# A change to a kernel

A Trainium2 kernel in Tile for eight cores. Each change is traced through the code before it is run; then its result is given, and at the end why.

## The kernel

This version passes the check below. Parts that the changes do not touch are left out, as marked.

~~~python
from contextlib import ExitStack
import numpy as np
import ml_dtypes
import concourse.bass as bass
import concourse.tile as tile
from concourse import mybir
from concourse.kernels.custom_comms.mesh import (
    tile_mesh_allgather_device,
    tile_mesh_alltoall_device,
)
F32 = mybir.dt.float32
BF16 = mybir.dt.bfloat16
FP16 = mybir.dt.float16
I32 = mybir.dt.int32
U32 = mybir.dt.uint32
AF = mybir.ActivationFunctionType
OP = mybir.AluOpType
AX = mybir.AxisListType
PSUM = bass.MemoryType.PSUM
DRAM = bass.MemoryType.DRAM
GROUPS = [list(range(8))]
N, D, H, DH = 2048, 512, 16, 32
E, I0, HID, CAP = 8, 384, 2048, 512
EPS = 1e-5
VW = 528
NACT = 12
# ... lines 27 to 35 left out
def _consts():
# ... lines 37 to 45 left out
    for cb in range(4):
# ... lines 47 to 57 left out
    ix = np.zeros((128, 16, 3))
# ... lines 59 to 69 left out
    return np.concatenate(arrs, axis=1).astype(ml_dtypes.bfloat16), off
def kernel(tc, ins, outs, dbg=None):
# ... lines 72 to 83 left out
    with (
# ... lines 85 to 90 left out
        tc.tile_pool(name="dr", bufs=1, space=DRAM) as dr,
    ):
        x0 = res.tile([128, 2, D], BF16, name="x0")
        nc.sync.dma_start(out=x0[:], in_=ins["x"][:, :].rearrange("(a p) f -> p a f", p=128))
        cp = cst.tile([128, carr.shape[1]], BF16, name="cp")
        nc.scalar.dma_start(out=cp[:], in_=cdram[:, :])
        def C(k):
            o, n = coff[k]
# ... lines 99 to 106 stand in the diff
        nc.sync.dma_start(out=adjR[:], in_=ins["adj"][bass.ds(pid * 256, 256), :].rearrange("(a p) n -> p a n", p=128))
        wout = w0.tile([128, 4, D], BF16, name="wout")
        bout = cst.tile([1, D], BF16, name="bout")
        adjC = w0.tile([128, 16, 256], BF16, name="adjC")
        gw = cst.tile([128, 4, E], BF16, name="gw")
        wr = cst.tile([128, 4, E], BF16, name="wr")
        br = cst.tile([128, E], BF16, name="br")
        wg, wu, wd = [], [], []
        wm = moe_w.enter_context(tc.sbuf_pool(name="wm", bufs=1, side="right"))
        for e in range(E):
            wg.append(wm.tile([128, 4, I0], BF16, name=f"wg{e}"))
            wu.append(wm.tile([128, 4, I0], BF16, name=f"wu{e}"))
            wd.append(wm.tile([128, 3, D], BF16, name=f"wd{e}"))
# ... lines 120 to 122 left out
        zero = cst.tile([128, 1024], BF16, name="zero")
        part = [dr.tile([N, 256], BF16, name=f"part{hf}") for hf in range(2)]
        gate_ = cst.tile([1, 2], BF16, name="gate_")
        def late_loads(after):
            with tc.manual_schedule(engines={mybir.EngineType.SP}):
# ... lines 128 to 138 left out
                nc.sync.dma_start(out=b1r[:], in_=ins["L1_ffn_b1"][0].rearrange("(h p) -> h p", p=128))
                nc.sync.dma_start(out=b2b[:], in_=ins["L1_ffn_b2"][0:1, :].to_broadcast([128, D]))
                nc.sync.dma_start(out=ohe[:], in_=eye[bass.ds(pid, 1), :].rearrange("o (p e) -> (o p) e", p=128))
                for hf in range(2):
                    nc.sync.dma_start(
                        out=part[hf][:].rearrange("(g p a) f -> p g (a f)", p=128, a=4),
                        in_=zero[:].rearrange("p (o f) -> p o f", o=1).to_broadcast([128, 4, 1024]),
# ... lines 146 to 156 stand in the diff
                self.st = sm.tile([128, 2, chunks, 6], F32, name=f"ln_st{chunks}")
                self.mv = sm.tile([128, 2, 2], F32, name="ln_mv")
                self.rs = sm.tile([128, 2], F32, name="ln_rs")
            def stats(self, a, c, src):
                nc.vector.bn_stats(out=self.st[:, a, c, :], in_=src)
            def finish(self, a, post=None):
                nc.vector.bn_aggr(out=self.mv[:, a, :], in_=self.st[:, a, :, :].rearrange("p c s -> p (c s)"))
                ve = sm.tile([128, 1], F32, name="ln_ve", bufs=4)
                nc.vector.tensor_scalar(out=ve[:], in0=self.mv[:, a, 1:2], scalar1=EPS, scalar2=None, op0=OP.add)
                nc.gpsimd.tensor_tensor(out=self.rs[:, a : a + 1], in0=ve[:], in1=mhalf[:, 0:1], op=OP.pow)
                if post is not None:
                    nc.gpsimd.tensor_tensor(out=self.rs[:, a : a + 1], in0=self.rs[:, a : a + 1], in1=post, op=OP.mult)
            def apply(self, a, src, dst):
                nc.vector.tensor_scalar(
                    out=dst, in0=src, scalar1=self.mv[:, a, 0:1], scalar2=self.rs[:, a : a + 1], op0=OP.subtract, op1=OP.mult,
                )
        def transpose_rows(src, dst, a, psp, on_act):
            pt = psp.tile([128, 4, 128], BF16, name="tp", bufs=2)
            for k in range(4):
                nc.tensor.transpose(out=pt[:, k, :], in_=src[:, k * 128 : (k + 1) * 128], identity=ident)
            if on_act:
                nc.scalar.copy(out=dst[:, :, a * 128 : (a + 1) * 128], in_=pt[:])
# ... lines 179 to 201 stand in the diff
                nc.tensor.matmul(w[:], lhsT=zero[:, 0:128], rhs=zero[:, 0:512], start=True, stop=True)
        x1 = res.tile([128, 2, D], F32, name="x1")
        x2 = res.tile([128, 2, D], F32, name="x2")
        x3 = res.tile([128, 2, D], F32, name="x3")
# ... lines 206 to 212 stand in the diff
        with tc.sbuf_pool(name="ga", bufs=1) as ga, tc.sbuf_pool(name="gq", bufs=2) as gq:
            Vall = ga.tile([128, 8, 2 * VW], BF16, name="Vall")
            FT = ga.tile([128, 8, 256], BF16, name="FT")
            R = ga.tile([128, 4, 256], BF16, name="R")
            with tc.psum_pool(name="p0", bufs=1) as p0:
                xn = ga.tile([128, 2, D], BF16, name="xn")
                xnT = ga.tile([128, 4, 256], BF16, name="xnT")
                ln = Norm(1)
# ... lines 221 to 226 stand in the diff
                nc.vector.tensor_copy(out=acs[:], in_=ac[:, 0:2])
                A1 = ga.tile([128, 4, 128], BF16, name="A1")
                A2 = ga.tile([128, 4, 128], BF16, name="A2")
                mA = C("mA").rearrange("p (k c) -> p k c", k=4)
                mDf = ga.tile([128, 4], F32, name="mDf")
                for a in range(2):
                    ln.apply(a, x0[:, a, :], xn[:, a, :])
# ... lines 234 to 238 left out
                seqT = ga.tile([128, 4, 256], BF16, name="seqT")
                for cb in range(4):
                    ps = p0.tile([128, 256], F32, name="sT", bufs=2)
                    for k in range(4):
                        nc.tensor.matmul(ps[:], lhsT=wseq[:, k, cb * 128 : (cb + 1) * 128], rhs=xnT[:, k, :], start=(k == 0), stop=(k == 3))
                    if cb % 2:
                        nc.scalar.copy(out=seqT[:, cb, :], in_=ps[:])
                    else:
# ... lines 247 to 262 stand in the diff
                    s2 = p0.tile([128, 16], F32, name="small", bufs=1)
                    for cb in range(4):
                        nc.tensor.matmul(s2[:], lhsT=seqT[:, cb, sl], rhs=A2[:, cb, 0:16], start=(cb == 0), stop=(cb == 3))
                    nc.scalar.activation(out=es[:, a, :], in_=s2[:], func=AF.Exp, scale=0.2)
                    if a == 1:
                        sq = p0.tile([128, D], F32, name="sq", bufs=2)
                        for k in range(4):
                            nc.tensor.matmul(sq[:], lhsT=xnT[:, k, sl], rhs=wseq[:, k, :], start=(k == 0), stop=(k == 3))
                        sqs.append(sq)
                    v = pay[:, a, :].rearrange("p (h c) -> p h c", h=H)
                    nc.vector.tensor_tensor(
                        out=v[:, :, 0:32], in0=sqs[a][:].rearrange("p (h c) -> p h c", h=H),
                        in1=es[:, a, :].rearrange("p (h o) -> p h o", o=1).to_broadcast([128, H, DH]), op=OP.mult,
                    )
                    nc.vector.tensor_copy(out=v[:, :, 32:33], in_=es[:, a, :].rearrange("p (h o) -> p h o", o=1))
# ... lines 278 to 283 stand in the diff
                    nc.tensor.matmul(s1[:], lhsT=A1[:, cb, :], rhs=seqT[:, cb, :], start=(cb == 0), stop=(cb == 3))
                EE = ga.tile([128, 256], BF16, name="EE")
                nc.scalar.activation(out=EE[:], in_=s1[:], func=AF.Exp, scale=0.8)
# ... lines 287 to 304 stand in the diff
            with (
                tc.psum_pool(name="pa", bufs=1) as pa, tc.psum_pool(name="pz", bufs=2) as pz,
            ):
                accM = [pa.tile([128, 15 * 33], F32, name=f"accM{ib}") for ib in range(2)]
                accC = pa.tile([128, 2, 33], F32, name="accC")
                def acc(ib, h):
                    return accC[:, ib, :] if h == 15 else accM[ib][:, h * 33 : h * 33 + 33]
                def zmm(dst, m, b):
                    g, sl = m % 4, 2 * (m // 4)
                    nc.tensor.matmul(
                        dst, lhsT=FTb[32 * g : 32 * g + 32, b, :],
                        rhs=R[32 * g : 32 * g + 32, sl : sl + 2, :].rearrange("p h i -> p (h i)"), start=True, stop=True,
                    )
                def attn(Q, b, heads):
                    for ib in range(2):
                        for h in heads:
                            nc.tensor.matmul(
                                acc(ib, h), lhsT=Q[:, h, ib * 128 : (ib + 1) * 128], rhs=Vb[:, b, h * 33 : h * 33 + 33],
                                start=False, stop=(b == 15), skip_group_check=True,
                            )
                def plain(b):
                    for ib in range(2):
                        nc.tensor.matmul(
# ... lines 328 to 338 stand in the diff
                        T = gq.tile([128, NACT, 256], BF16, name="T")
                        Q = gq.tile([128, H, 256], BF16, name="Q")
                    for t in range(3):
                        if b < 16:
                            z = pz.tile([128, 4, 256], F32, name="z")
                            zf = z[:].rearrange("p h i -> p (h i)")
                            zmm(zf[:, 0:512], 2 * t, b)
                            zmm(zf[:, 512:1024], 2 * t + 1, b)
                            if t != 1:
                                c = t // 2
# ... lines 349 to 375 stand in the diff
                    v = accM[ib][:].rearrange("p (h c) -> p h c", h=15)
                    nc.vector.reciprocal(out=rc[:, 0:15], in_=v[:, :, 32])
                    nc.vector.reciprocal(out=rc[:, 15:16], in_=accC[:, ib, 32:33])
                    nc.vector.tensor_tensor(
                        out=hid[:, ib, 0:480].rearrange("p (h c) -> p h c", h=15), in0=v[:, :, 0:32],
                        in1=rc[:, 0:15].rearrange("p (h o) -> p h o", o=1).to_broadcast([128, 15, 32]), op=OP.mult,
                    )
                    nc.vector.tensor_scalar(out=hid[:, ib, 480:512], in0=accC[:, ib, 0:32], scalar1=rc[:, 15:16], scalar2=None, op0=OP.mult)
            dump("hid", hid[:])
            with tc.psum_pool(name="p1", bufs=1) as p1:
                hT = ga.tile([128, 4, 256], BF16, name="hT")
# ... lines 387 to 397 stand in the diff
                    nc.scalar.activation(out=ex, in_=o[:], func=AF.Exp)
                    nc.vector.scalar_tensor_tensor(out=ex, in0=ex, scalar=1.0, in1=xm1[:, a, :], op0=OP.min, op1=OP.add)
# ... lines 400 to 405 stand in the diff
        dump("x1", x1[:])
        w1 = late.enter_context(tc.sbuf_pool(name="w1", bufs=1))
        W1 = w1.tile([128, 4, HID], BF16, name="W1")
# ... lines 409 to 429 stand in the diff
                            y = p4.tile([128, D], F32, name="y")
                            for ic in range(3):
                                nc.tensor.matmul(y[:], lhsT=aT[:, ic, a * 128 : (a + 1) * 128], rhs=wd[e][:, ic, :], start=(ic == 0), stop=(ic == 2))
                            src = x1 if e == 0 else x2
                            nc.vector.scalar_tensor_tensor(out=x2[:, a, :], in0=y[:], scalar=cw[:, a, e : e + 1], in1=src[:, a, :], op0=OP.mult, op1=OP.add)
                    for e in range(E):
                        aT = mq.tile([128, 3, 256], BF16, name="aT")
                        for ic in range(3):
                            gu = p3.tile([128, 2, 256], F32, name="gu")
                            cs = slice(ic * 128, (ic + 1) * 128)
# ... lines 440 to 446 left out
                        if e == 4:
# ... lines 448 to 450 left out
                                    nc.tensor.matmul(dg[:, a : a + 1], lhsT=sym[:, b, a * 128 : (a + 1) * 128], rhs=C("ones")[:, 0:1], start=(b == 0), stop=(b == 15))
                            dgs = sm.tile([128, 2], F32, name="dgs")
                            nc.vector.tensor_scalar(out=dgs[:], in0=dg[:], scalar1=0.5, scalar2=1.0, op0=OP.mult, op1=OP.add)
                            nc.gpsimd.tensor_tensor(out=dinv[:], in0=dgs[:], in1=mhalf[:], op=OP.pow)
                            nc.gpsimd.tensor_scalar(out=hd[:], in0=dinv[:], scalar1=0.5, scalar2=None, op0=OP.mult)
                        if prev is not None:
                            down(*prev)
                        prev = (e, aT)
                    down(*prev)
# ... lines 460 to 506 stand in the diff
            selT = fe.tile([16, 256], BF16, name="selT")
            selA = fe.tile([16, 8, 256], BF16, name="selA")
            ohb = fe.tile([16, 2], BF16, name="ohb")
            with tc.psum_pool(name="p7", bufs=1) as p7:
                ohbb = sm.tile([1, 24], BF16, name="ohbb")
                nc.vector.memset(ohbb[:], 0.0)
                nc.vector.tensor_copy(out=ohbb[:, 8:16], in_=ohe[0:1, :])
                ohp = p7.tile([16, 2], F32, name="ohp")
                nc.tensor.matmul(ohp[:, 0:1], lhsT=ohbb[:, 8:24], rhs=C("ones")[0:1, 0:1], start=True, stop=True)
                nc.tensor.matmul(ohp[:, 1:2], lhsT=ohbb[:, 0:16], rhs=C("ones")[0:1, 0:1], start=True, stop=True)
                nc.vector.tensor_copy(out=ohb[:], in_=ohp[:])
                xT4 = fe.tile([128, 4, 256], BF16, name="xT4")
# ... lines 519 to 537 stand in the diff
            ids = fe.tile([128, 4], I32, name="ids")
            with tc.psum_pool(name="p8", bufs=1) as p8:
                se = p8.tile([128, 16, 2], F32, name="se")
                selAf = selA[:].rearrange("e r t -> e (r t)")
                for b in range(16):
# ... lines 543 to 551 stand in the diff
                nc.vector.tensor_copy(out=seb[:], in_=ses[:])
                rk = p8.tile([128, 16], F32, name="rk")
                nc.tensor.matmul(rk[:], lhsT=C("ones"), rhs=csb[:], start=True, stop=False)
# ... lines 555 to 562 stand in the diff
                nc.vector.tensor_reduce(out=sb_[:], in_=ge[:, :, 1:4], axis=AX.X, op=OP.add)
                qq = fe.tile([128, 16], F32, name="qq")
                nc.vector.scalar_tensor_tensor(out=qq[:], in0=sb_[:], scalar=-128.0, in1=slot[:], op0=OP.mult, op1=OP.add)
# ... lines 566 to 573 stand in the diff
                    in0=oh4[:].rearrange("p b (s o) -> p b s o", o=1).to_broadcast([128, 16, 4, 4]),
                    in1=ixg[:].rearrange("p b (o c) -> p b o c", o=1).to_broadcast([128, 16, 4, 4]), op=OP.mult,
                )
# ... lines 577 to 583 stand in the diff
                fi = fe.tile([128, 4], F32, name="fi")
                nc.vector.scalar_tensor_tensor(out=fi[:], in0=pis[:, :, 1], scalar=256.0, in1=pis[:, :, 0], op0=OP.mult, op1=OP.add)
                nc.vector.tensor_copy(out=idg[:], in_=fi[:])
                trow = table[:].rearrange("r (a c) -> (r a) c", a=2)
                for s in range(4):
                    nc.gpsimd.indirect_dma_start(
                        out=xg[:, s, :], out_offset=None, in_=trow,
                        in_offset=bass.IndirectOffsetOnAxis(ap=idg[:, s : s + 1].bitcast(U32), axis=0),
                    )
                em = fe.tile([128, 4], F32, name="em")
                nc.vector.tensor_scalar(out=em[:], in0=pis[:, :, 2], scalar1=-4096.0, scalar2=4096.0, op0=OP.mult, op1=OP.add)
# ... lines 595 to 643 stand in the diff
~~~

## The check

Each version is built for the chip and then run in the instruction-level simulator with its race detector on. The run must end, and the outputs must be finite and agree with the reference within bounds. A version can fail by a data race, a semaphore race, a deadlock, NaN or inf, wrong values, a read of memory that it has not written, or a refusal by the build. The simulator fills memory that was never written with NaN and refuses most reads of bytes that still belong to an earlier tile. Tile gives a tile its slot at its first write; tiles of one tag take their slots in the order in which the code first writes them, while other ready work may be reordered; a deadlock over slots is found when the kernel is built.

## Change 1, to the kernel above

~~~diff
--- before.py
+++ after.py
@@ -99,8 +99,8 @@
             return cp[:, o : o + n]
         ident = C("ident")
         a12 = cst.tile([32, 2], BF16, name="a12")
-        nc.gpsimd.dma_start(out=a12[:, 0:1], in_=ins["L0_gnn_a1"][:].rearrange("(d o) -> d o", o=1))
-        nc.gpsimd.dma_start(out=a12[:, 1:2], in_=ins["L0_gnn_a2"][:].rearrange("(d o) -> d o", o=1))
+        nc.scalar.dma_start(out=a12[:, 0:1], in_=ins["L0_gnn_a1"][:].rearrange("(d o) -> d o", o=1))
+        nc.scalar.dma_start(out=a12[:, 1:2], in_=ins["L0_gnn_a2"][:].rearrange("(d o) -> d o", o=1))
         wseq = w0.tile([128, 4, D], BF16, name="wseq")
         nc.sync.dma_start(out=wseq[:], in_=ins["L0_gnn_W_seq"][:, :].rearrange("(k p) n -> p k n", p=128))
         adjR = w0.tile([128, 2, N], BF16, name="adjR")
@@ -146,11 +146,14 @@
                     )
         mhalf = cst.tile([128, 2], F32, name="mhalf")
         nc.gpsimd.memset(mhalf[:], -0.5)
-        nc.gpsimd.memset(zero[:], 0.0)
+        nc.vector.memset(zero[:, 0:512], 0.0)
         iota8 = cst.tile([128, 8], F32, name="iota8")
-        nc.gpsimd.iota(iota8[:], pattern=[[1, 8]], base=0, channel_multiplier=0, allow_small_or_imprecise_dtypes=True)
-        iotaS = cst.tile([128, CAP], FP16, name="iotaS")
-        nc.gpsimd.iota(iotaS[:], pattern=[[1, CAP]], base=1, channel_multiplier=0, allow_small_or_imprecise_dtypes=True)
+        iotaS = cst.tile([128, 128], FP16, name="iotaS")
+        def late_consts():
+            nc.gpsimd.memset(zero[:, 512:1024], 0.0)
+            nc.gpsimd.iota(iota8[:], pattern=[[1, 8]], base=0, channel_multiplier=0, allow_small_or_imprecise_dtypes=True)
+            nc.gpsimd.iota(iotaS[:], pattern=[[1, 128]], base=1, channel_multiplier=0, allow_small_or_imprecise_dtypes=True)
+            nc.gpsimd.tensor_scalar(out=xm1[:], in0=x0[:], scalar1=-1.0, scalar2=None, op0=OP.add)
         class Norm:
             def __init__(self, chunks):
                 self.chunks = chunks
@@ -179,23 +182,31 @@
             else:
                 nc.vector.tensor_copy(out=dst[:, :, a * 128 : (a + 1) * 128], in_=pt[:])
         def top2(lg, sel, wt):
-            v8 = sm.tile([128, 8], F32, name="t2_v")
-            ix = sm.tile([128, 8], U32, name="t2_i")
-            ixf = sm.tile([128, 2], F32, name="t2_f")
-            ex = sm.tile([128, 8], F32, name="t2_e")
-            nm = sm.tile([128, 1], F32, name="t2_n")
-            ssum = sm.tile([128, 1], F32, name="t2_s")
-            nc.vector.max(out=v8[:], in_=lg)
-            nc.vector.max_index(out=ix[:], in_max=v8[:], in_values=lg)
-            nc.vector.tensor_scalar(out=nm[:], in0=v8[:, 0:1], scalar1=-1.0, scalar2=None, op0=OP.mult)
-            nc.scalar.activation(out=ex[:], in_=lg, func=AF.Exp, bias=nm[:])
-            nc.vector.tensor_copy(out=ixf[:], in_=ix[:, 0:2])
-            nc.vector.tensor_scalar(out=sel, in0=iota8[:], scalar1=ixf[:, 0:1], scalar2=None, op0=OP.is_equal)
-            nc.vector.scalar_tensor_tensor(out=sel, in0=iota8[:], scalar=ixf[:, 1:2], in1=sel, op0=OP.is_equal, op1=OP.add)
-            nc.vector.tensor_tensor(out=ex[:], in0=ex[:], in1=sel, op=OP.mult)
-            nc.vector.tensor_reduce(out=ssum[:], in_=ex[:], axis=AX.X, op=OP.add)
-            nc.vector.reciprocal(out=ssum[:], in_=ssum[:])
-            nc.vector.tensor_scalar(out=wt, in0=ex[:], scalar1=ssum[:, 0:1], scalar2=None, op0=OP.mult)
+            v8 = sm.tile([128, 2, 8], F32, name="t2_v")
+            ix = sm.tile([128, 2, 8], U32, name="t2_i")
+            ixf = sm.tile([128, 2, 2], F32, name="t2_f")
+            d = sm.tile([128, 2, 1], F32, name="t2_d")
+            g = sm.tile([128, 2, 2], F32, name="t2_g")
+            oh = sm.tile([128, 2, 2, 8], F32, name="t2_o")
+            for a in range(2):
+                nc.vector.max(out=v8[:, a, :], in_=lg[:, a, :])
+            for a in range(2):
+                nc.vector.max_index(out=ix[:, a, :], in_max=v8[:, a, :], in_values=lg[:, a, :])
+            nc.vector.tensor_tensor(out=d[:], in0=v8[:, :, 1:2], in1=v8[:, :, 0:1], op=OP.subtract)
+            nc.scalar.activation(out=g[:, :, 1:2], in_=d[:], func=AF.Exp)
+            nc.vector.tensor_copy(out=ixf[:], in_=ix[:, :, 0:2])
+            for j in range(2):
+                nc.vector.tensor_tensor(
+                    out=oh[:, :, j, :], in0=iota8[:].rearrange("p (o e) -> p o e", o=1).to_broadcast([128, 2, 8]),
+                    in1=ixf[:, :, j : j + 1].to_broadcast([128, 2, 8]), op=OP.is_equal,
+                )
+            nc.vector.tensor_scalar(out=g[:, :, 0:1], in0=g[:, :, 1:2], scalar1=1.0, scalar2=None, op0=OP.add)
+            if sel is not None:
+                nc.vector.tensor_tensor(out=sel, in0=oh[:, :, 0, :], in1=oh[:, :, 1, :], op=OP.add)
+            nc.vector.reciprocal(out=g[:, :, 0:1], in_=g[:, :, 0:1])
+            nc.vector.tensor_tensor(out=oh[:, :, 1, :], in0=oh[:, :, 1, :], in1=g[:, :, 1:2].to_broadcast([128, 2, 8]), op=OP.mult)
+            nc.vector.tensor_tensor(out=oh[:, :, 1, :], in0=oh[:, :, 1, :], in1=oh[:, :, 0, :], op=OP.add)
+            nc.vector.tensor_tensor(out=wt, in0=oh[:, :, 1, :], in1=g[:, :, 0:1].to_broadcast([128, 2, 8]), op=OP.mult)
         def warm(psp, n, tag="warm", bufs=1):
             w = psp.tile([128, 512], F32, name=tag, bufs=bufs)
             for _ in range(n):
@@ -206,7 +217,6 @@
         adjT = res.tile([128, 16, 256], BF16, name="adjT")
         dinv = res.tile([128, 2], F32, name="dinv")
         xm1 = x2
-        nc.gpsimd.tensor_scalar(out=xm1[:], in0=x0[:], scalar1=-1.0, scalar2=None, op0=OP.add)
         moT = late.enter_context(tc.sbuf_pool(name="moT", bufs=1))
         sym = moT.tile([128, 16, 256], BF16, name="sym")
         late.enter_context(tc.manual_schedule(engines={mybir.EngineType.PE, mybir.EngineType.DVE, mybir.EngineType.Activation}))
@@ -221,6 +231,7 @@
                 for a in range(2):
                     ln.stats(a, 0, x0[:, a, :])
                     ln.finish(a)
+                warm(p0, 24, "sq", 2)
                 ac = p0.tile([128, 16], F32, name="small", bufs=1)
                 nc.tensor.matmul(ac[:, 0:2], lhsT=C("rep")[0:32, :], rhs=a12[:], start=True, stop=True)
                 acs = ga.tile([128, 2], F32, name="acs")
@@ -247,16 +258,16 @@
                         nc.vector.tensor_copy(out=seqT[:, cb, :], in_=ps[:])
                 pay = ga.tile([128, 2, VW], BF16, name="pay")
                 es = ga.tile([128, 2, H], F32, name="es")
+                s2T = p0.tile([128, 256], F32, name="sT", bufs=2)
+                for cb in range(4):
+                    nc.tensor.matmul(s2T[:], lhsT=A2[:, cb, :], rhs=seqT[:, cb, :], start=(cb == 0), stop=(cb == 3))
+                FTo = ga.tile([128, 256], BF16, name="FTo")
+                nc.scalar.activation(out=FTo[:], in_=s2T[:], func=AF.Exp, scale=0.8)
                 sqs = []
                 sq = p0.tile([128, D], F32, name="sq", bufs=2)
                 for k in range(4):
                     nc.tensor.matmul(sq[:], lhsT=xnT[:, k, 0:128], rhs=wseq[:, k, :], start=(k == 0), stop=(k == 3))
                 sqs.append(sq)
-                s2T = p0.tile([128, 256], F32, name="sT", bufs=2)
-                for cb in range(4):
-                    nc.tensor.matmul(s2T[:], lhsT=A2[:, cb, :], rhs=seqT[:, cb, :], start=(cb == 0), stop=(cb == 3))
-                FTo = ga.tile([128, 256], BF16, name="FTo")
-                nc.scalar.activation(out=FTo[:], in_=s2T[:], func=AF.Exp, scale=0.8)
                 tile_mesh_allgather_device(tc, FT[:], FTo[:], "R p f -> S p R f", replica_groups=GROUPS)
                 for a in range(2):
                     sl = slice(a * 128, (a + 1) * 128)
@@ -278,6 +289,7 @@
                 tile_mesh_allgather_device(
                     tc, Vall[:], pay[:].rearrange("p a c -> p (a c)"), "R p f -> S p R f", replica_groups=GROUPS
                 )
+                late_consts()
                 late_loads(Vall[0:1, 0, 0:2])
                 s1 = p0.tile([128, 256], F32, name="sT", bufs=2)
                 for cb in range(4):
@@ -287,18 +299,18 @@
                 for q in range(4):
                     nc.vector.tensor_scalar(out=R[:, q, :], in0=EE[:], scalar1=mDf[:, q : q + 1], scalar2=None, op0=OP.mult)
                 for q in range(8):
-                    pt = p0.tile([128, 2, 256], BF16, name="adt", bufs=1)
+                    pt = p0.tile([128, 4, 128], BF16, name="tp", bufs=2)
                     for bb in range(2):
                         b = q * 2 + bb
                         for a in range(2):
-                            nc.tensor.transpose(out=pt[:, bb, a * 128 : (a + 1) * 128], in_=adjR[:, a, b * 128 : (b + 1) * 128], identity=ident)
+                            nc.tensor.transpose(out=pt[:, 2 * bb + a, :], in_=adjR[:, a, b * 128 : (b + 1) * 128], identity=ident)
+                    dst = adjT[:, 2 * q : 2 * q + 2, :].rearrange("p b i -> p (b i)")
+                    src = pt[:].rearrange("p k i -> p (k i)")
                     if q % 2:
-                        nc.scalar.copy(out=adjT[:, 2 * q : 2 * q + 2, :], in_=pt[:])
+                        nc.scalar.copy(out=dst, in_=src)
                     else:
-                        nc.vector.tensor_copy(out=adjT[:, 2 * q : 2 * q + 2, :], in_=pt[:])
-                warm(p0, 14, "sq", 2)
-            for q in range(8):
-                nc.gpsimd.tensor_tensor(out=sym[:, 2 * q : 2 * q + 2, :], in0=adjC[:, 2 * q : 2 * q + 2, :], in1=adjT[:, 2 * q : 2 * q + 2, :], op=OP.add)
+                        nc.vector.tensor_copy(out=dst, in_=src)
+                warm(p0, 6, "sq", 2)
             Vb = Vall[:].rearrange("p r (a c) -> p (r a) c", a=2)
             FTb = FT[:].rearrange("p r (a c) -> p (r a) c", a=2)
             hid = ga.tile([128, 2, D], BF16, name="hid")
@@ -328,11 +340,14 @@
                             accM[ib][:, 0 : NACT * 33], lhsT=adjT[:, b, ib * 128 : (ib + 1) * 128], rhs=Vb[:, b, 0 : NACT * 33],
                             start=False, stop=False, skip_group_check=True,
                         )
-                def mul(Q, T, b, t):
-                    nc.vector.tensor_tensor(
+                def mul(eng, Q, T, b, t):
+                    eng.tensor_tensor(
                         out=Q[:, 4 * t : 4 * t + 4, :], in0=T[:, 4 * t : 4 * t + 4, :],
                         in1=adjT[:, b : b + 1, :].to_broadcast([128, 4, 256]), op=OP.mult,
                     )
+                for ib in range(2):
+                    nc.tensor.matmul(accM[ib][:], lhsT=zero[:, 0:128], rhs=zero[:, 0 : 15 * 33], start=True, stop=False, skip_group_check=True)
+                nc.tensor.matmul(accC[:].rearrange("p a c -> p (a c)"), lhsT=zero[:, 0:128], rhs=zero[:, 0:66], start=True, stop=False, skip_group_check=True)
                 prev = None
                 for b in range(17):
                     if b < 16:
@@ -349,27 +364,28 @@
                                 zc = pz.tile([128, 2, 256], F32, name="zc", bufs=1)
                                 zmm(zc[:].rearrange("p h i -> p (h i)"), 6 + c, b)
                             nc.scalar.activation(out=T[:, 4 * t : 4 * t + 4, :], in_=z[:], func=AF.Relu)
+                            if t == 0:
+                                mul(nc.gpsimd, Q, T, b, 0)
                             if t != 1:
                                 nc.vector.scalar_tensor_tensor(
                                     out=Q[:, 12 + 2 * c : 14 + 2 * c, :], in0=zc[:], scalar=1.0,
                                     in1=adjT[:, b : b + 1, :].to_broadcast([128, 2, 256]), op0=OP.max, op1=OP.mult,
                                 )
                         if t == 0 and prev is not None:
-                            mul(prev[0], prev[1], b - 1, 2)
-                        if t > 0 and b < 16:
-                            mul(Q, T, b, t - 1)
-                        if b == 0 and t == 2:
-                            for ib in range(2):
-                                nc.tensor.matmul(accM[ib][:], lhsT=zero[:, 0:128], rhs=Vb[:, 0, 0 : 15 * 33], start=True, stop=False, skip_group_check=True)
-                            nc.tensor.matmul(accC[:].rearrange("p a c -> p (a c)"), lhsT=zero[:, 0:128], rhs=Vb[:, 0, 0:66], start=True, stop=False, skip_group_check=True)
+                            mul(nc.vector, prev[0], prev[1], b - 1, 2)
+                        if t == 1 and b >= 4:
+                            for q in ((b - 4,) if b < 14 else (2 * b - 18, 2 * b - 17)):
+                                nc.vector.tensor_tensor(out=sym[:, q, :], in0=adjC[:, q, :], in1=adjT[:, q, :], op=OP.add)
+                        if t == 2 and b < 16:
+                            mul(nc.vector, Q, T, b, 1)
                         if prev is not None:
                             if t == 0:
                                 plain(b - 1)
                                 attn(prev[0], b - 1, (12, 13, 14, 15))
                             elif t == 1:
-                                attn(prev[0], b - 1, (0, 1, 2, 3, 4, 5))
+                                attn(prev[0], b - 1, (4, 5, 6, 7, 0, 1))
                             else:
-                                attn(prev[0], b - 1, (6, 7, 8, 9, 10, 11))
+                                attn(prev[0], b - 1, (2, 3, 8, 9, 10, 11))
                     prev = (Q, T) if b < 16 else None
                 for ib in range(2):
                     rc = sm.tile([128, 16], F32, name="rc")
@@ -387,11 +403,14 @@
                 xn2 = ga.tile([128, 2, D], BF16, name="xn2")
                 xT = moT.tile([128, 4, 256], BF16, name="xT")
                 ln = Norm(1)
+                os_ = [p1.tile([128, D], F32, name="o", bufs=2) for _ in range(2)]
+                warm(p1, 6)
+                for a in range(2):
+                    nc.tensor.matmul(os_[a][:], lhsT=C("ones")[0:1, :], rhs=bout[:], start=True, stop=False)
                 for a in range(2):
                     transpose_rows(hid[:, a, :], hT, a, p1, True)
                 for a in range(2):
-                    o = p1.tile([128, D], F32, name="o", bufs=2)
-                    nc.tensor.matmul(o[:], lhsT=C("ones")[0:1, :], rhs=bout[:], start=True, stop=False)
+                    o = os_[a]
                     for k in range(4):
                         nc.tensor.matmul(o[:], lhsT=hT[:, k, a * 128 : (a + 1) * 128], rhs=wout[:, k, :], start=False, stop=(k == 3))
                     ex = x3[:, a, :]
@@ -400,6 +419,7 @@
                     nc.vector.scalar_tensor_tensor(out=x1[:, a, :], in0=o[:], scalar=0.0, in1=ex, op0=OP.max, op1=OP.add)
                     ln.stats(a, 0, x1[:, a, :])
                     ln.finish(a)
+                warm(p1, 16)
                 for a in range(2):
                     ln.apply(a, x1[:, a, :], xn2[:, a, :])
                     transpose_rows(xn2[:, a, :], xT, a, p1, True)
@@ -409,21 +429,20 @@
         nc.sync.dma_start(out=W1[:], in_=ins["L1_ffn_W1"][0].rearrange("(k p) n -> p k n", p=128))
         W2 = w1.tile([128, 16, D], BF16, name="W2")
         nc.sync.dma_start(out=W2[:], in_=ins["L1_ffn_W2"][0].rearrange("(k p) n -> p k n", p=128))
-        U = w1.tile([128, 2, 8, D], BF16, name="U")
-        u = w1.tile([128, 2, 2, 256], BF16, name="u")
+        U = [w1.tile([128, 8, D], BF16, name=f"U{hf}") for hf in range(2)]
+        u = [w1.tile([128, 2, 256], BF16, name=f"u{hf}") for hf in range(2)]
         hd = w1.tile([128, 2], F32, name="hd")
         with tc.sbuf_pool(name="mq", bufs=3) as mq:
             cw = mq.tile([128, 2, E], F32, name="cw", bufs=1)
             with tc.psum_pool(name="p3", bufs=4) as p3, tc.psum_pool(name="p4", bufs=2) as p4:
                 with tc.psum_pool(name="p2", bufs=1) as p2:
+                    pl = p2.tile([128, 2, E], F32, name="pl", bufs=1)
                     for a in range(2):
-                        pl = p2.tile([128, E], F32, name="pl", bufs=1)
                         for k in range(4):
-                            nc.tensor.matmul(pl[:], lhsT=xT[:, k, a * 128 : (a + 1) * 128], rhs=gw[:, k, :], start=(k == 0), stop=(k == 3))
-                        lg = sm.tile([128, E], F32, name="lg")
-                        nc.vector.tensor_copy(out=lg[:], in_=pl[:])
-                        sl_ = sm.tile([128, E], F32, name="sel")
-                        top2(lg[:], sl_[:], cw[:, a, :])
+                            nc.tensor.matmul(pl[:, a, :], lhsT=xT[:, k, a * 128 : (a + 1) * 128], rhs=gw[:, k, :], start=(k == 0), stop=(k == 3))
+                    lg = sm.tile([128, 2, E], F32, name="lg")
+                    nc.vector.tensor_copy(out=lg[:], in_=pl[:])
+                    top2(lg[:], None, cw[:])
                     prev = None
                     def down(e, aT):
                         for a in range(2):
@@ -460,47 +479,49 @@
         moe_w.close()
         dump("x2", x2[:])
         fe = late.enter_context(tc.sbuf_pool(name="fe", bufs=1))
-        Zg = fe.tile([128, 2, 8, D], BF16, name="Zg")
-        zt = fe.tile([128, 2, 2, 256], BF16, name="zt")
+        Zg = [fe.tile([128, 8, D], BF16, name=f"Zg{hf}") for hf in range(2)]
+        zt = [fe.tile([128, 2, 256], BF16, name=f"zt{hf}") for hf in range(2)]
         ln = Norm(1)
         for a in range(2):
             ln.stats(a, 0, x2[:, a, :])
             ln.finish(a, post=dinv[:, a : a + 1])
         for hf in range(2):
             for a in range(2):
-                ln.apply(a, x2[:, a, hf * 256 : (hf + 1) * 256], u[:, hf, a, :])
-            tile_mesh_allgather_device(tc, U[:, hf], u[:, hf].rearrange("p a c -> p (a c)"), "R p f -> S p R f", replica_groups=GROUPS)
+                ln.apply(a, x2[:, a, hf * 256 : (hf + 1) * 256], u[hf][:, a, :])
+            tile_mesh_allgather_device(tc, U[hf][:], u[hf][:].rearrange("p a c -> p (a c)"), "R p f -> S p R f", replica_groups=GROUPS)
         ln3 = Norm(2)
         with tc.psum_pool(name="p6", bufs=1) as p6:
-            zps = [p6.tile([128, 2, 256], F32, name=f"zp{hf}") for hf in range(2)]
-            warm(p6, 10)
+            zps = [p6.tile([128, 512], F32, name=f"zp{i}") for i in range(4)]
+            yps = [p6.tile([128, 512], F32, name=f"yp{i}") for i in range(4)]
+            for _ in range(14):
+                nc.tensor.matmul(yps[3][:], lhsT=zero[:, 0:128], rhs=zero[:, 0:512], start=True, stop=True)
             for hf in range(2):
-                Ub = U[:, hf].rearrange("p r (a c) -> p (r a) c", a=2)
-                zp = zps[hf]
-                for a in range(2):
-                    nc.tensor.matmul(zp[:, a, :], lhsT=C("two"), rhs=u[:, hf, a, :], start=True, stop=False)
+                Ub = U[hf][:].rearrange("p r (a c) -> p (r a) c", a=2)
+                for a in range(2):
+                    zp = zps[2 * hf + a][:, 0:256]
+                    nc.tensor.matmul(zp, lhsT=C("two"), rhs=u[hf][:, a, :], start=True, stop=False)
                     for b in range(16):
-                        nc.tensor.matmul(zp[:, a, :], lhsT=sym[:, b, a * 128 : (a + 1) * 128], rhs=Ub[:, b, :], start=False, stop=(b == 15))
+                        nc.tensor.matmul(zp, lhsT=sym[:, b, a * 128 : (a + 1) * 128], rhs=Ub[:, b, :], start=False, stop=(b == 15))
                     if a:
-                        nc.scalar.activation(out=zt[:, hf, a, :], in_=zp[:, a, :], func=AF.Copy, scale=hd[:, a : a + 1])
+                        nc.scalar.activation(out=zt[hf][:, a, :], in_=zp, func=AF.Copy, scale=hd[:, a : a + 1])
                     else:
-                        nc.vector.tensor_scalar(out=zt[:, hf, a, :], in0=zp[:, a, :], scalar1=hd[:, a : a + 1], scalar2=None, op0=OP.mult)
-                tile_mesh_allgather_device(tc, Zg[:, hf], zt[:, hf].rearrange("p a c -> p (a c)"), "R p f -> S p R f", replica_groups=GROUPS)
+                        nc.vector.tensor_scalar(out=zt[hf][:, a, :], in0=zp, scalar1=hd[:, a : a + 1], scalar2=None, op0=OP.mult)
+                tile_mesh_allgather_device(tc, Zg[hf][:], zt[hf][:].rearrange("p a c -> p (a c)"), "R p f -> S p R f", replica_groups=GROUPS)
             for hf in range(2):
-                Zb = Zg[:, hf].rearrange("p r (a c) -> p (r a) c", a=2)
-                yp = p6.tile([128, 2, 256], F32, name=f"yp{hf}")
-                for a in range(2):
+                Zb = Zg[hf][:].rearrange("p r (a c) -> p (r a) c", a=2)
+                for a in range(2):
+                    yp = yps[2 * hf + a][:, 0:256]
                     for b in range(16):
-                        nc.tensor.matmul(yp[:, a, :], lhsT=adjT[:, b, a * 128 : (a + 1) * 128], rhs=Zb[:, b, :], start=(b == 0), stop=(b == 15))
+                        nc.tensor.matmul(yp, lhsT=adjT[:, b, a * 128 : (a + 1) * 128], rhs=Zb[:, b, :], start=(b == 0), stop=(b == 15))
                     cs = slice(hf * 256, (hf + 1) * 256)
-                    nc.vector.tensor_tensor(out=x3[:, a, cs], in0=yp[:, a, :], in1=x2[:, a, cs], op=OP.add)
+                    nc.vector.tensor_tensor(out=x3[:, a, cs], in0=yp, in1=x2[:, a, cs], op=OP.add)
                     ln3.stats(a, hf, x3[:, a, cs])
+                    if hf:
+                        ln3.finish(a)
         dump("x3", x3[:])
         if True:
             row = fe.tile([128, 2, D], BF16, name="row")
             table = dr.tile([8 * 128, 2 * D], BF16, name="table")
-            for a in range(2):
-                ln3.finish(a)
             for a in range(2):
                 ln3.apply(a, x3[:, a, :], row[:, a, :])
             tile_mesh_allgather_device(tc, table[:], row[:].rearrange("p a c -> p (a c)"), "R p f -> S (R p) f", replica_groups=GROUPS)
@@ -519,19 +540,25 @@
                 for a in range(2):
                     transpose_rows(row[:, a, :], xT4, a, p7, a == 1)
                 st_ = p7.tile([16, 256], F32, name="st_")
-                sw = fe.tile([128, 2, 16], F32, name="sw")
                 swb = fe.tile([128, 2, 16], BF16, name="swb")
-                for a in range(2):
-                    pl = p7.tile([128, E], F32, name="pl7", bufs=2)
+                pl = p7.tile([128, 2, E], F32, name="pl7", bufs=1)
+                for a in range(2):
                     for k in range(4):
-                        nc.tensor.matmul(pl[:], lhsT=xT4[:, k, a * 128 : (a + 1) * 128], rhs=wr[:, k, :], start=(k == 0), stop=(k == 3))
-                    lg = sm.tile([128, E], F32, name="lg")
-                    nc.vector.tensor_tensor(out=lg[:], in0=pl[:], in1=br[:], op=OP.add)
-                    top2(lg[:], sw[:, a, 0:8], sw[:, a, 8:16])
-                    nc.vector.tensor_copy(out=swb[:, a, :], in_=sw[:, a, :])
+                        nc.tensor.matmul(pl[:, a, :], lhsT=xT4[:, k, a * 128 : (a + 1) * 128], rhs=wr[:, k, :], start=(k == 0), stop=(k == 3))
+                lg = sm.tile([128, 2, E], F32, name="lg")
+                nc.vector.tensor_tensor(out=lg[:], in0=pl[:], in1=br[:].rearrange("p (o e) -> p o e", o=1).to_broadcast([128, 2, E]), op=OP.add)
+                top2(lg[:], swb[:, :, 0:8], swb[:, :, 8:16])
+                warm(p7, 4)
+                for a in range(2):
                     nc.tensor.matmul(st_[:, a * 128 : (a + 1) * 128], lhsT=swb[:, a, :], rhs=ident, start=True, stop=True)
                 nc.vector.tensor_copy(out=selT[:], in_=st_[:])
             tile_mesh_allgather_device(tc, selA[:], selT[:], "R e t -> S e R t", replica_groups=GROUPS)
+            ixg = fe.tile([128, 16, 4], F32, name="ixg")
+            nc.vector.tensor_copy(out=ixg[:, :, 0:3], in_=C("ix").rearrange("p (b c) -> p b c", c=3))
+            csx = fe.tile([128, 17], F32, name="csx")
+            nc.vector.memset(csx[:, 0:1], 0.0)
+            ge = fe.tile([128, 16, 5], F32, name="ge")
+            nc.vector.memset(ge[:, :, 0:1], 1.0)
             xg = fe.tile([128, 4, D], BF16, name="xg")
             gate = fe.tile([128, 4], F32, name="gate")
             idg = fe.tile([128, 4], I32, name="idg")
@@ -543,9 +570,7 @@
                     nc.tensor.matmul(se[:, b, :], lhsT=selAf[:, b * 128 : (b + 1) * 128], rhs=ohb[:], start=True, stop=True)
                 ses = fe.tile([128, 16], F32, name="ses")
                 seb = fe.tile([128, 16], BF16, name="seb")
-                csx = fe.tile([128, 17], F32, name="csx")
                 csb = fe.tile([128, 16], BF16, name="csb")
-                nc.vector.memset(csx[:, 0:1], 0.0)
                 nc.vector.tensor_copy(out=ses[:], in_=se[:, :, 0])
                 nc.vector.tensor_tensor_scan(out=csx[:, 1:17], data0=ses[:], data1=ses[:], initial=0.0, op0=OP.add, op1=OP.bypass)
                 nc.vector.tensor_copy(out=csb[:], in_=csx[:, 0:16])
@@ -555,8 +580,6 @@
                 nc.tensor.matmul(rk[:], lhsT=C("tri"), rhs=seb[:], start=False, stop=True)
                 slot = fe.tile([128, 16], F32, name="slot")
                 nc.vector.scalar_tensor_tensor(out=slot[:], in0=rk[:], scalar=1.0, in1=ses[:], op0=OP.add, op1=OP.mult)
-                ge = fe.tile([128, 16, 5], F32, name="ge")
-                nc.vector.memset(ge[:, :, 0:1], 1.0)
                 for k in range(1, 5):
                     nc.vector.tensor_scalar(out=ge[:, :, k : k + 1], in0=slot[:].rearrange("p (b o) -> p b o", o=1), scalar1=128.0 * k, scalar2=None, op0=OP.is_gt)
                 sb_ = fe.tile([128, 16], F32, name="sb_")
@@ -566,8 +589,6 @@
                 oh4 = fe.tile([128, 16, 4], F32, name="oh4")
                 nc.vector.tensor_tensor(out=oh4[:], in0=ge[:, :, 0:4], in1=ge[:, :, 1:5], op=OP.subtract)
                 vals = fe.tile([128, 16, 4, 4], BF16, name="vals")
-                ixg = fe.tile([128, 16, 4], F32, name="ixg")
-                nc.vector.tensor_copy(out=ixg[:, :, 0:3], in_=C("ix").rearrange("p (b c) -> p b c", c=3))
                 nc.vector.tensor_copy(out=ixg[:, :, 3:4], in_=se[:, :, 1:2])
                 nc.vector.tensor_tensor(
                     out=vals[:].rearrange("p b s c -> p b s c"),
@@ -577,7 +598,8 @@
                 S = fe.tile([128, 16, 128], BF16, name="S")
                 pi = p8.tile([128, 16], F32, name="pi")
                 for b in range(16):
-                    nc.vector.tensor_scalar(out=S[:, b, :], in0=iotaS[:, 0:128], scalar1=qq[:, b : b + 1], scalar2=None, op0=OP.is_equal)
+                    eng = nc.gpsimd if b in (2, 5, 8, 11, 14) else nc.vector
+                    eng.tensor_scalar(out=S[:, b, :], in0=iotaS[:], scalar1=qq[:, b : b + 1], scalar2=None, op0=OP.is_equal)
                     nc.tensor.matmul(pi[:], lhsT=S[:, b, :], rhs=vals[:, b, :, :].rearrange("p s c -> p (s c)"), start=(b == 0), stop=(b == 15))
                 pis = fe.tile([128, 4, 4], F32, name="pis")
                 nc.vector.tensor_copy(out=pis[:].rearrange("p s c -> p (s c)"), in_=pi[:])
@@ -595,49 +617,66 @@
                 nc.vector.tensor_tensor(out=em[:], in0=em[:], in1=fi[:], op=OP.add)
                 nc.vector.tensor_copy(out=ids[:], in_=em[:])
                 nc.vector.tensor_copy(out=gate[:], in_=pis[:, :, 3])
-            xgT = fe.tile([128, 4, 512], BF16, name="xgT")
-            hTt = fe.tile([128, 16, 512], BF16, name="hTt")
+            xgT = [fe.tile([128, 4, 256], BF16, name=f"xgT{h}") for h in range(2)]
+            hTt = [fe.tile([128, 16, 256], BF16, name=f"hTt{h}") for h in range(2)]
             yo = fe.tile([128, 2, 4, 256], BF16, name="yo")
-            fin = fe.tile([128, 2, 2, 256], BF16, name="fin")
+            fin = [fe.tile([128, 2, 256], BF16, name=f"fin{hf}") for hf in range(2)]
             back, finA = U, Zg
-            with tc.psum_pool(name="p9", bufs=2) as p9:
-                b1T = p9.tile([128, 16], BF16, name="b1T", bufs=1)
+            with tc.psum_pool(name="p9", bufs=1) as p9:
+                b1T = p9.tile([128, 16], BF16, name="b1T")
                 nc.tensor.transpose(out=b1T[:], in_=b1r[:], identity=ident[0:16, 0:16])
                 b1s = fe.tile([128, 16], F32, name="b1s")
                 nc.vector.tensor_copy(out=b1s[:], in_=b1T[:])
                 bg = fe.tile([128, 4, D], F32, name="bg")
-                warm(p9, 12, "ph", 2)
-                for s in range(4):
-                    transpose_rows(xg[:, s, :], xgT, s, p9, s % 2 == 1)
+                warm(p9, 14, "ph", 3)
+                for h in range(2):
+                    for s in range(2):
+                        transpose_rows(xg[:, 2 * h + s, :], xgT[h], s, p9, s == 1)
+                    for hb in range(16):
+                        ph = p9.tile([128, 512], F32, name="ph", bufs=3)
+                        for k in range(4):
+                            nc.tensor.matmul(ph[:, 0:256], lhsT=W1[:, k, hb * 128 : (hb + 1) * 128], rhs=xgT[h][:, k, :], start=(k == 0), stop=(k == 3))
+                        nc.scalar.activation(out=hTt[h][:, hb, :], in_=ph[:, 0:256], func=AF.Gelu, bias=b1s[:, hb : hb + 1])
                 for s in range(4):
                     nc.vector.tensor_scalar(out=bg[:, s, :], in0=b2b[:], scalar1=gate[:, s : s + 1], scalar2=None, op0=OP.mult)
-                for hb in range(16):
-                    ph = p9.tile([128, 512], F32, name="ph")
-                    for k in range(4):
-                        nc.tensor.matmul(ph[:], lhsT=W1[:, k, hb * 128 : (hb + 1) * 128], rhs=xgT[:, k, :], start=(k == 0), stop=(k == 3))
-                    nc.scalar.activation(out=hTt[:, hb, :], in_=ph[:], func=AF.Gelu, bias=b1s[:, hb : hb + 1])
-                for hf in range(2):
+                last = {}
+                def w2(hf, s):
                     cs = slice(hf * 256, (hf + 1) * 256)
-                    for s in range(4):
-                        py = p9.tile([128, 256], F32, name="py", bufs=2)
-                        for hb in range(16):
-                            nc.tensor.matmul(py[:], lhsT=hTt[:, hb, s * 128 : (s + 1) * 128], rhs=W2[:, hb, cs], start=(hb == 0), stop=(hb == 15))
-                        nc.vector.scalar_tensor_tensor(out=yo[:, hf, s, :], in0=py[:], scalar=gate[:, s : s + 1], in1=bg[:, s, cs], op0=OP.mult, op1=OP.add)
-                        nc.gpsimd.indirect_dma_start(
-                            out=part[hf][:], out_offset=bass.IndirectOffsetOnAxis(ap=ids[:, s : s + 1].bitcast(U32), axis=0),
-                            in_=yo[:, hf, s, :], in_offset=None, bounds_check=N - 1, oob_is_err=False,
-                        )
-                    tile_mesh_alltoall_device(tc, back[:, hf], part[hf][:].rearrange("(q a) f -> q (a f)", a=2), "R (S p) f -> S p R f", replica_groups=GROUPS)
-            with tc.psum_pool(name="p10", bufs=2) as p10:
-                for hf in range(2):
-                    cs = slice(hf * 256, (hf + 1) * 256)
-                    pf_ = p10.tile([128, 512], F32, name="pf_")
+                    py = p9.tile([128, 512], F32, name="ph", bufs=3)[:, 0:256]
+                    for hb in range(16):
+                        nc.tensor.matmul(py, lhsT=hTt[s // 2][:, hb, s % 2 * 128 : s % 2 * 128 + 128], rhs=W2[:, hb, cs], start=(hb == 0), stop=(hb == 15))
+                    nc.vector.scalar_tensor_tensor(out=yo[:, hf, s, :], in0=py, scalar=gate[:, s : s + 1], in1=bg[:, s, cs], op0=OP.mult, op1=OP.add)
+                    i = nc.gpsimd.indirect_dma_start(
+                        out=part[hf][:], out_offset=bass.IndirectOffsetOnAxis(ap=ids[:, s : s + 1].bitcast(U32), axis=0),
+                        in_=yo[:, hf, s, :], in_offset=None, bounds_check=N - 1, oob_is_err=False,
+                    ).ins
+                    for j in last.get(hf, []):
+                        tc.declare_no_dep(i, j, reason="the slots name distinct rows")
+                    last.setdefault(hf, []).append(i)
+                def exchange(hf):
+                    tile_mesh_alltoall_device(tc, back[hf][:], part[hf][:].rearrange("(q a) f -> q (a f)", a=2), "R (S p) f -> S p R f", replica_groups=GROUPS)
+                def total(hf, a):
+                    pf_ = p9.tile([128, 512], F32, name="pf_", bufs=2)[:, 0:256]
                     for r in range(8):
-                        nc.tensor.matmul(pf_[:], lhsT=ident, rhs=back[:, hf, r, :], start=(r == 0), stop=(r == 7))
-                    nc.vector.tensor_tensor(out=fin[:, hf], in0=pf_[:].rearrange("p (a c) -> p a c", a=2), in1=x3[:, :, cs], op=OP.add)
-                    tile_mesh_allgather_device(tc, finA[:, hf], fin[:, hf].rearrange("p a c -> p (a c)"), "R p f -> S p R f", replica_groups=GROUPS)
-                for hf in range(2):
-                    cs = slice(hf * 256, (hf + 1) * 256)
-                    nc.sync.dma_start(
-                        out=out[:, cs].rearrange("(r a p) f -> p r a f", a=2, p=128), in_=finA[:, hf].rearrange("p r (a c) -> p r a c", a=2)
-                    )
+                        nc.tensor.matmul(pf_, lhsT=ident, rhs=back[hf][:, r, a * 256 : (a + 1) * 256], start=(r == 0), stop=(r == 7))
+                    nc.vector.tensor_tensor(out=fin[hf][:, a, :], in0=pf_, in1=x3[:, a, hf * 256 : (hf + 1) * 256], op=OP.add)
+                for s in range(4):
+                    w2(0, s)
+                w2(1, 0)
+                exchange(0)
+                for s in range(1, 4):
+                    w2(1, s)
+                total(0, 0)
+                total(0, 1)
+                tile_mesh_allgather_device(tc, finA[0][:], fin[0][:].rearrange("p a c -> p (a c)"), "R p f -> S p R f", replica_groups=GROUPS)
+                exchange(1)
+                nc.sync.dma_start(
+                    out=out[:, 0:256].rearrange("(r a p) f -> p r a f", a=2, p=128), in_=finA[0][:].rearrange("p r (a c) -> p r a c", a=2)
+                )
+                ov = out[:, 256:512].rearrange("(r a p) f -> a p r f", a=2, p=128)
+                fv = [fe.tile([128, 8, 256], BF16, name=f"finB{a}") for a in range(2)]
+                for a in range(2):
+                    total(1, a)
+                    tile_mesh_allgather_device(tc, fv[a][:], fin[1][:, a, :], "R p f -> S p R f", replica_groups=GROUPS)
+                for a in range(2):
+                    nc.sync.dma_start(out=ov[a], in_=fv[a][:])
~~~

### Trace

1. Hunks in diff order.
 - `a12` loads move to `nc.scalar`.
 - `zero` is split: columns 0:512 on DVE, 512:1024 in `late_consts()`. The iotas and `xm1` move there too, and `iotaS` shrinks to [128,128].
 - `top2` handles both row blocks at once.
 - p0: a 24-matmul warm on tag `sq`, `s2T` earlier, tag `adt` merged into `tp`.
 - Attention: the t=0 product goes to GpSimd, the `sym` adds go to DVE in the loop, accumulators are zeroed from `zero`.
 - p1: bias matmuls are hoisted.
 - U, u, Zg, zt are split by half; p6 gets eight tiles.
 - Router: batched `pl`; `csx`, `ge`, `ixg` prepared earlier; five S blocks on GpSimd.
 - FFN: halves `xgT`, `hTt`, `fin`; new pool layout p9; `declare_no_dep` on the scatters; a new order of exchanges; new `finB0`, `finB1`.

2. `a12`: does a scalar-queue DMA have to cast? The Trainium skill's DMA page allows a cast only from GpSimd. `a12` is BF16; the dtype of `ins["L0_gnn_a1"]` is not printed. `x0` and `wseq` are BF16 tiles loaded by `nc.sync` from the same input set, so those inputs need no cast. For a1 and a2 this is likely but not proved; a small refusal risk stays.

3. `zero`: who writes what before each read? The warm matmuls read `zero[:, 0:128]` and `zero[:, 0:512]`; the accumulator zeroing reads 0:495 and 0:66. All lie in the DVE half. The part fill reads all 1024 columns in `late_loads`, called right after `late_consts()`, whose first line writes 512:1024. Closed by that call order.

4. `xm1`, `iota8`, `iotaS`: `late_consts` is defined before `xm1 = x2` but called after it, so the name resolves. `xm1` is first read in the p1 epilogue, `iota8` in the first `top2`, `iotaS` at S. Each read follows the write in program order and gets its dependency. `iotaS` was read only as `iotaS[:, 0:128]`, so 128 columns suffice.

5. `top2` arithmetic: v0 ≥ v1, d = v1−v0, g1 = exp(d), g0 = 1/(1+g1). `oh` gets the two one-hot rows. `sel` is their sum, taken before `oh[:, :, 1, :]` is scaled. Then wt = (oh1·g1 + oh0)·g0, giving 1/(1+e) and e/(1+e). The old code normalised the same two exponentials. `ixf` is written before use, and the first call passes `sel=None`, which is guarded. Shapes: iota8 [128,1,8] and ixf [128,2,1] both broadcast to [128,2,8]. Values agree.

6. `pl` [128,2,E]: does the a=1 start destroy a=0? Both groups share one bank. Group a=0 finishes k=3 before a=1 begins, and the Trainium skill's PSUM page says `first_mm` clears bits and not data. The copy reads `pl[:]` after both. Closed; `pl7` is the same case.

7. p0 banks: sq 2, sT 2, small 1, tp 2 = 7. Tag `sq` order is warm, sq0, sq1, warm: sq1 takes the first warm's slot, which has no reader to wait for, and the last warm takes sq0's slot after its v multiply. Tag `sT` order is ps0..3, s2T, s1, each evacuated in turn. For the transposes, flat position 2·bb+a times 128 equals bb·256 + a·128, which is the `(b i)` order of `dst`. Values hold.

8. Attention loop, b=0: t=0 writes T[0:4], GpSimd writes Q[0:4], DVE writes Q[12:14]; t=2 writes Q[14:16] and Q[4:8]. At b=1, t=0, DVE writes Q[8:12] of b=0 and PE reads 12–15; t=1 reads 4–7, 0, 1; t=2 reads 2, 3, 8–11. All 16 heads occur once and after their writes. At b=16 no new T or Q is made and prev is b=15. GpSimd operands T, adjT and Q are all in SBUF, so the PSUM ban is not touched.

9. Do two Q slots lock up? Q(2) needs Q(0), whose last attn is at b=1, t=2, earlier in PE order and dependent on nothing of b=2. T(2) needs T(0), last read by the mul at b=1, t=0. No cycle.

10. `sym`: b=4..13 give q=0..9; b=14 gives 10, 11; b=15 gives 12, 13; b=16 gives 14, 15. All sixteen, once each. DVE waits at b=4 for adjC; the lines that load it are left out, but nothing printed makes that load wait for later DVE work. The reads at e==4 follow.

11. Accumulators: accM0, accM1 and accC hold one bank each; z takes 2 banks × 2 and zc 1: eight in all. The starts now precede every accumulate. `plain` and `attn` use start=False on columns that the zero matmul wrote: 495 and 66. Sums are kept.

12. p1: the os_ tiles are two banks, with tp 2 and warm 1. The bias group stays open during warm and the transposes, but those write other banks, so no bits of `o` are cleared before its start=False matmuls.

13. p6: four zp and four yp tiles of 2 KiB make exactly eight banks. The warm writes yps[3]; its later group begins with start at b=0. Each a has its own bank, so an evacuation does not collide with PE. `ln3.finish(a)` runs only at hf=1 after both chunks' stats. U, Zg, u and zt keep their total size and layout.

14. Router: p7 holds ohp, tp 2, st_, pl7, warm = 6 banks. `ixg`'s fourth column is still written from `se` before use. S blocks on GpSimd read iotaS and qq in SBUF; PE consumes blocks in order with start at 0 and stop at 15.

15. SBUF: finB adds 8192 B. The fe tiles come to about 80,500 B, w1 51,232, res 22,560, moT 10,240, w0 24,576 if still open, and printed constants a few KiB: near 200,000 B, against about 208 KiB. This total is not exact, since some tiles are left out, but the margin exceeds 5 KiB.

16. p9: b1T 1, tp 2, ph 3, pf_ 2 = 8. `transpose_rows(xg[:, 2*h+s, :], xgT[h], s)` fills columns s·128; `w2` reads `hTt[s // 2]` at s%2·128, so s=3 reads half 1, columns 128:256. Correct.

17. Scatters: may they overlap unordered? The four scatters of one half write token rows. A filled slot carries a distinct token of this expert; an empty slot has pis 0 and id 4096, above N−1, and is dropped. So no bytes coincide, and the skill's unique-index warning is met. Each scatter still needs the zero fill: Pool waited for it at the first one. Is the exchange ordered after all four, not only the last? `declare_no_dep(i, j)` names only scatter pairs, so the exchange's own reads keep their dependencies; how the builder keeps four writers in its history is not printed. This is the riskiest point.

18. Exchanges: alltoall gives back [128, 8, 512] with a·256 columns; `total` adds identity products to x3[:, a, ...], as the fused form did. For half 1, gathering fin[1][:, a, :] into fv[a] [128,8,256] matches ov[a] [p, r, f]. finA[0] reuses Zg[0] after its yp matmuls. All cores emit the same order: alltoall 0, gather 0, alltoall 1, gathers. No wait needs a later one.

19. Weighing: no certain fault appears. The riskiest new access is the alltoall read of `part[hf]` after four unordered scatters; after it, the dtype of a1. The forecast is a pass.

Verdict before the run: it passes the check (chance of passing: 77 in 100).

### Result

The version passed the check.

## Why change 1 passed

A near version read memory that it had not written, or went out of bounds:

~~~text
concourse.bass_interp.WorkerFailure: Worker process crashed during simulation: 1 (exit code 1), 2 (exit code 1), 3 (exit code 1), 4 (exit code 1), 5 (exit code 1), 6 (exit code 1), 7 (exit code 1), 8 (exit code 1)
Worker 1 raised RuntimeError: Attempt to read data for sbuf tensor zero_162 (id: 44) accessed memory that's partially uninitialized
(The other workers' errors are in this exception's `raised`, and on stderr.)
~~~

From that version to this one:

~~~diff
--- before.py
+++ after.py
@@ -290,6 +290,6 @@
                     tc, Vall[:], pay[:].rearrange("p a c -> p (a c)"), "R p f -> S p R f", replica_groups=GROUPS
                 )
+                late_consts()
                 late_loads(Vall[0:1, 0, 0:2])
-                late_consts()
                 s1 = p0.tile([128, 256], F32, name="sT", bufs=2)
                 for cb in range(4):
~~~

The change splits the zeroing of `zero`: `nc.vector.memset(zero[:, 0:512], 0.0)` stays early, while columns 512:1024 are written only inside `late_consts()`. The one printed read of the upper half is the fill of `part[hf]` in `late_loads`, with `in_=zero[:].rearrange("p (o f) -> p o f", o=1).to_broadcast([128, 4, 1024])`. It reads all 1024 columns.

What keeps it right is that `late_consts()` stands directly above `late_loads(Vall[0:1, 0, 0:2])`. Tile builds its dependencies from accesses in the order in which the code traces them (a rule of Tile; the message agrees with it), so the SP load waits for the GpSimd memset.

The near version differs only in having the two calls the other way round. There the fill is traced before its writer, so nothing makes it wait for that memset; at most the memset waits for the fill. The message, "sbuf tensor zero_162 ... partially uninitialized", fits: columns 0:512 were written and 512:1024 were not. It names the tensor and not the reading instruction; the fill is the likely reader, since every other printed read of `zero` stays within columns 0:512.

The trace in hindsight. Step 3 decided it: it names the fill's full width and the call order that the near version reverses. Step 19 ranks the scatters as riskiest instead; no near run shown bears on them.

One step slips, without effect on the verdict. Step 12 says that the bias group stays open during warm, but `warm(p1, 6)` is emitted before the bias matmuls and `warm(p1, 16)` after both groups have stopped. The groups are open across the transposes and each other's matmuls, which write other banks, so the step's conclusion stands. Recounted: `sym` 10 + 2 + 2 + 2 = 16; banks 7 in p0, 8 in attention, 8 in p6, 6 in p7, 8 in p9.

The pass settles the dtype doubt of step 2 for the build, and the space doubt of step 15. Steps 10 and 15 rest partly on left-out lines. Step 17 leaves open how the builder keeps four writers for the exchange; the pass found no fault there in the simulator and settles nothing for the chip.

To carry over. When an initialisation is split or moved into a helper called later, check that each read of the deferred part, such as a full-width DMA source, is traced after the helper's call.
